# A change to a kernel

A Trainium2 kernel in raw Bass. Each change is traced through the code before it is run; then its result is given, and at the end why.

## The inputs

The reference program's inputs, by name, type and shape:

~~~text
x: float32 [16, 256, 320]
ctx_2048: float32 [16, 256, 512]
fside_S_0: float32 [256]
L0_xattn_Wq: float32 [320, 320]
L0_xattn_Wk: float32 [512, 320]
L0_xattn_Wv: float32 [512, 320]
L0_xattn_Wk_ip: float32 [512, 320]
L0_xattn_Wv_ip: float32 [512, 320]
L0_xattn_Wout: float32 [320, 320]
L0_xattn_bout: float32 [320]
L1_xattn_W_q: float32 [320, 320]
L1_xattn_W_k: float32 [512, 320]
L1_xattn_W_v: float32 [512, 320]
L1_xattn_W_k_ip: float32 [512, 320]
L1_xattn_W_v_ip: float32 [512, 320]
L1_xattn_W_out: float32 [320, 320]
L1_xattn_b_out: float32 [320]
~~~

## The kernel

This version passes the check below. Parts that the changes do not touch are left out, as marked.

~~~python
from contextlib import ExitStack
import concourse.bass as bass
from concourse import mybir
F32 = mybir.dt.float32
F32R = mybir.dt.float32r
I32 = mybir.dt.int32
ALU = mybir.AluOpType
ACT = mybir.ActivationFunctionType
AX = mybir.AxisListType
B, S, C, CD, H, D = 16, 256, 320, 512, 20, 16
T = 256
HG = 4
NGRP = H // HG
SLOT = 32
CK, CC = 112, (0, 112, 208)
TWICE = 3 * CK - C
CO, TWICE_O = (0, 112, 209), 3 * CK - C - 1
MT = [(0, 112), (112, 112), (224, 96)]
OF_GROUP = ((0,), (0, 1), (1,), (1, 2), (2,))
KC = CD // 128
Q_PARTS = (0, 1, 0)
K_PARTS = (0, 0, 1)
KQ, KM = 65, 65
STACKS = 2 * len(Q_PARTS)
LEAD, ROWS = 11, 2
SCALE = float(D) ** -0.5
EPS = 1e-12
ROOT_STEPS, ROOT_SEED = 12, float(0x5f3759df)
NP = 8
S1, G1 = B * H, B * NGRP
T0, T1 = -2 * H, 2 * S1 + 4 * H
NT0, NI0, NV0, TRK0 = 77, T - 77, D + 1, KM + 4
NT, NI, NV, TRK1 = T - 4, 4, D + 6, KM + 2
N2 = NT - 128
NIP = B * NI
NS, NZ = 4, 6
AT0 = dict(q=(-9, -5, -1), k=(-8, -4, 0), spill=(-7, -3, 1), x_in=-22, xts=-14, c_in=-15, cts=-1, tl=2, norm=3, g0=3, tpt=4,
           sem=6, v=(10, 14, 18), xb_in=53, pv_out=HG + 2, sum_in=46, rec=48, rs_out=50, rows_in=(52, 54, 56), mul=(54, 56, 58), hi=(55, 57, 59), lo=(56, 58, 60), om=(64, 67), y=(65, 68), yt=(72, 73), out=69, out_t=74)
AT1 = dict(q=(0, 4, 9), k=(1, 5, 10), spill=(2, 6, 11), x_in=-22, xts=-9, c_in=-15, ctn=-4, cts=-2, v=(6, 8), gr=(12, 13), gl=(13, 14),
           kbd=9, scm=17, vip_in=38, vip=46, cmb=48, rs=((48, 49, 50, 51, 52, 53), (48, 49, 50, 51, 52, 53)), inv=56, f0=60, f2=61, sub=64, tx=65, sum=68, f1=71,
           ptt=72, hst=(74, 76), htl=(75, 77), om=(78, 82), y=(79, 83), out=84, xb_in=66)
NORM, ONCE = -9, -6
ROOTS = tuple(range(2 * H, 2 * H + 32, 4))
FILL0, WV0, WO0 = 4 - H, (-7 - H, -3 - H), -8
WQ_IN, WQ_HI, WQ_LO = S1 - 39, S1 - 35, S1 - 34
WK_IN, WK_HI, WK_LO = S1 - 38, S1 - 33, S1 - 32
WV_IN, WV_HI, WV_LO = S1 - 28, S1 - 24, S1 - 23
WO_IN, WO_HI, WO_LO = S1 + 28, S1 + 32, S1 + 33
MASKS_IN, SMALL, PADS, SEL_IN = S1 - 21, S1 - 19, S1 - 30, S1 - 16
ONES_OF = (S1 - 18, S1 + 2)
def of0(t, off):
    b, r = divmod(t - off, H)
    return b + 1 if r == 0 and 0 <= b + 1 < B else None
def of1(t, off):
    return of0(t - S1, off)
def both(t, off0, off1):
    return [b for b in (of0(t, off0), None if of1(t, off1) is None else B + of1(t, off1)) if b is not None]
def due_group(t, off, lo=0, hi=2 * G1):
    g, r = divmod(t - off, HG)
    return g if r == 0 and lo <= g < hi else None
def stacked(b):
    return 16 * STACKS * b + (16 if b > B else 0)
def mrows(g):
    return 16 * (g // 2 + 1)
class Ring:
    def __init__(self, banks):
        self.banks, self.freed, self.until, self.bank = banks, [None] * len(banks), [T0] * len(banks), {}
    def take(self, key, freed, until, among):
        n = min(range(among), key=lambda i: self.until[i])
        free, self.freed[n], self.until[n] = self.freed[n], freed, until
        self.bank[key] = self.banks[n]
        return self.bank[key], free
def product(e, out, pairs):
    for n, (lhs, rhs) in enumerate(pairs):
        ins = e.matmul(out, lhs, rhs, start=(n == 0), stop=(n == len(pairs) - 1))
    return ins
def product3(e, out, lhs, rhs, cut_l, cut_r, chunks):
    return product(e, out, [(cut_l(lhs[i], c), cut_r(rhs[j], c)) for c in range(chunks) for i, j in ((0, 0), (1, 0), (0, 1))])
def semaphores(nc, ctx, names):
    return {n: ctx.enter_context(nc.semaphore("s_" + n)) for n in names.split()}
def whole(w_dr):
    return w_dr.rearrange("(k p) n -> p k n", p=128)
def build(nc, ctx, a, parts_h, sel_h, rows_h, vall, pv_h, sums_h, x1, x1_t, out):
    def tiles(stack):
        def sb(name, shape, dt=F32):
            return stack.enter_context(nc.sbuf_tensor(name, shape, dt))
        def pair(name, shape):
            return sb(name + "H", shape, F32R), sb(name + "L", shape, F32R)
        return sb, pair
    with ExitStack() as raw:
        sb, _ = tiles(raw)
        WQR, WKR, WVR, WOR = ([sb(f"{n}R{i}", [128, k, C]) for i in range(2)] for n, k in (("WQ", 3), ("WK", KC), ("WV", KC), ("WO", 3)))
    sb, pair = tiles(ctx)
    WQ, WK, WV, WO = pair("WQ", [128, 3, C]), pair("WK", [128, KC, C]), pair("WV", [128, KC, C]), pair("WO", [128, 3, C])
    IDENT, MASK, HALF = sb("IDENT", [128, 128]), sb("MASK", [128, 2]), sb("HALF", [128, 8])
    XT, XTS = sb("XT", [128, 3, S]), pair("XTS", [128, 3, S])
    CT, CTS = sb("CT", [128, KC, T]), pair("CTS", [128, KC, T])
    QKF, PARTS = sb("QKF", [128, 3, 2 * S]), sb("PARTS", [128, 3, 2, 2 * S], F32R)
    QS, KS = sb("QS", [TRK0, H, S], F32R), sb("KS", [TRK0, H, T], F32R)
    MX, MN, NH = sb("MX", [128, 2, 2, 2 * HG]), sb("MN", [128, 2, 2, 4 * HG], F32R), sb("NH", [128, 2, 8 * HG])
    P, PVS = sb("P", [128, NP, 2 * S]), sb("PVS", [128, 2 * S])
    HS, HT, XB = sb("HS", [128, 2, C + 1]), pair("HT", [128, 3, S]), sb("XB", [128, 2, C])
    VB = sb("VB", [128, 2, 2, H, SLOT])
    KIP, RN = sb("KIP", [128, 3, NIP]), sb("RN", [128, 2, NIP])
    ZS = [sb(f"ZS{k}", [128, S]) for k in range(3)]
    with ExitStack() as first:
        sb, pair = tiles(first)
        with ExitStack() as raw:
            WVIR = [raw.enter_context(nc.sbuf_tensor(f"WVIR{i}", [128, KC, C], F32)) for i in range(2)]
        WVI = pair("WVI", [128, KC, C])
        VA, TA, ST = sb("VA", [NT0, 2, H, SLOT]), sb("TA", [128, 2, 2 * S]), sb("ST", [128, 2, 2 * S])
        SN, TMP = sb("SN", [128, 2, 2, NI0]), sb("TMP", [128, 2, 2, NI0])
        G0, TP, TPT, TPM = sb("G0", [NT0, T]), sb("TP", [128, 2, NT0]), sb("TPT", [NT0, S]), sb("TPM", [128, 4, 2])
        sb("in_on1", [128, 1392])
        SUMS, MASKR = sb("SUMS", [80, 2, 128]), sb("MASKR", [80, 128])
        OT, RB = sb("OT", [CK, 2, 2 * S]), sb("RB", [CK, 2, 2 * S])
        YT, IPONE = sb("YT", [128, 3, S]), sb("IPONE", [128, H])
    with ExitStack() as second:
        sb, pair = tiles(second)
        PH, KMASK, KBD = sb("PH", [128, NS, 2 * S], F32R), sb("KMASK", [128, 8, 4]), sb("KBD", [128, 3, 8, 4])
        VMASK, E21 = sb("VMASK", [80, C]), sb("E21", [128, SLOT])
        sb("in_wvi", [128, 32])
        SC, RZ = sb("SC", [128, 3, 2, 80]), sb("RZ", [128, 2, H])
        sb("in_va", [128, 118])
        VIP = sb("VIP", [80, 2, C + 1])
        PM, ZP = sb("PM", [128, 2, 2 * S]), sb("ZP", [128, 2, 2 * S])
        GH, GL = sb("GH", [128, 2, 3, 128], F32R), sb("GL", [128, 2, 3, 128], F32R)
# ... lines 128 to 130 left out
        PT, FM = sb("PT", [80, S]), sb("FM", [128, 3, 2, H])
    ZS += [PVS[:, S:2 * S]]
    def bank(name):
        return ctx.enter_context(nc.psum_tensor(name, [128, 512], F32))
    NAT = [bank(f"NAT{k}") for k in range(2)]
    TR = [bank(f"TR{k}") for k in range(2)]
    PV = bank("PV")
    ring = Ring([bank(f"MISC{k}") for k in range(2)] + [bank("GP")])
    GP = ring.banks[2]
    def take(key, freed, t, slots=None):
        return ring.take(key, freed, t + (slots or (1.3 if t < S1 else 0.8)), 3 if t < S1 - 2 else 2)
    flat = P[:, :, :].rearrange("p r n -> p (r n)")
    ki_raw, vi_raw = (flat[:, n:n + KC * C].rearrange("p (k n) -> p k n", n=C) for n in (0, KC * C))
    CIP, SQ = (flat[:, n:n + KC * NIP].rearrange("p (k n) -> p k n", n=NIP) for n in (2 * KC * C, 2 * KC * C + KC * NIP))
    ONES, VALL = flat[:, 3072:3200], flat[0:NIP, 3200:3200 + C]
# ... lines 146 to 151 left out
    FILLS, PV_OUTS = 8, HG * 16
    block = ctx.enter_context(nc.Block())
    def of_v(b):
        return 3 * min(b, B) + 2 * max(b - B, 0)
    def of_ht(b, i):
        return 3 * b + 3 if b < B else 3 * B + 2 * (b - B) + i + 1
    def heads_of(b):
        return ON1[:, b % 2, :, :].rearrange("p a (h s) -> p a h s", s=NV)
    def tr_free(e, s):
        if s >= 2:
            e.wait_ge(q["sum"] if s - 2 < S1 else q["exp"], s - 1)
    def root_step(e, b, n):
        z, y, w = NRM[:, 0, :, :], NRM[:, 1, :, :], NRM[:, 2, :, :]
        if n == 0:
            if b == 0:
                e.wait_ge(q["ht_lo"], 3 * B)
                e.wait_ge(q["pv"], G1)
            e.wait_ge(q["on"], NGRP * (b + 1))
            e.tensor_scalar(z, heads_of(b)[:, :, :, D + 5], 1e-30, None, ALU.max).then_inc(q["nrm"], 1)
            return
# ... lines 172 to 182 left out
    def parts_low(e, b, m):
        mn, w = MT[m][1], S + T if b < B else S + NT
        e.tensor_tensor(PARTS[0:mn, m, 1, 0:w], QKF[0:mn, m, 0:w], PARTS[0:mn, m, 0, 0:w].bitcast(F32), ALU.subtract).then_inc(q["qk_lo"], 1)
    @block.tensor
    def _(e):
        for t in range(T0, T1):
            g = due_group(t, HG + 5, G1)
            if g is not None:
                k, free = take(("on", g), (q["on"], g - G1 + 1), t, 0.5)
                e.wait_ge(*free)
                e.wait_ge(q["pvs"], g + 1)
                for i in range(2):
                    ins = e.transpose(k[:, i * 128:(i + 1) * 128], PVS[:, i * 128:(i + 1) * 128], IDENT[:, :])
                ins.then_inc(q["ont"], 1)
            b = of0(t, AT0["sem"])
# ... lines 198 to 314 left out
            for i, off in enumerate(AT1["hst"]):
                b = of1(t, off)
                if b is not None:
                    k, free = take(("hst", B + b, i), (q["ht_lo"], of_ht(B + b, i)), t, 1.4)
                    e.wait_ge(*free)
                    if i == 0:
                        e.wait_ge(q["tx"], b + 1)
                        e.wait_ge(q["pt"], b + 1)
                        e.wait_ge(q["vip"], b + 1)
                    for c, c0 in enumerate(CO):
                        e.matmul(k[0:CK, c * 128:(c + 1) * 128], HS[:, i, c0:c0 + CK], IDENT[:, :], start=True, stop=False, is_transpose=True)
                        ins = e.matmul(k[0:CK, c * 128:(c + 1) * 128], VIP[:, b % 2, c0:c0 + CK], PT[:, i * 128:(i + 1) * 128], start=False, stop=True)
                    ins.then_inc(q["hst"], 1)
            for i in range(2):
                for b in both(t, AT0["om"][i], AT1["om"][i]):
# ... lines 330 to 333 left out
                    if i == 0 and b == B:
                        e.wait_ge(q["w1_lo"], 4)
                    e.wait_ge(q["ht_lo"], of_ht(b, i))
                    product3(e, k[:, 0:C], HT, WO, lambda x, c: x[0:CK, c, i * 128:(i + 1) * 128],
                             lambda w, c: w[0:CK, c, :], 3).then_inc(q["om"], 1)
            for i, off in enumerate(AT0["yt"]):
                b = of0(t, off)
                if b is not None:
# ... lines 342 to 344 left out
                    for c, c0 in enumerate(CC):
                        ins = e.transpose(k[0:CK, c * 128:(c + 1) * 128], XB[:, i, c0:c0 + CK], IDENT[:, :])
                    ins.then_inc(q["yt"], 1)
            for m in range(3):
                for b in both(t, AT0["q"][m], AT1["q"][m]):
# ... lines 350 to 415 left out
            if b is not None:
                k, free = take(("scm", b), (q["sc"], b + 1), t)
                e.wait_ge(*free)
                e.wait_ge(q["kbd"], 2 * (b + 1))
                e.wait_ge(q["qk_f"], 3 * (B + b + 1))
                for i in range(2):
                    for m, (_, mn) in enumerate(MT):
                        w = mn // 4
                        ins = e.matmul(k[:, i * 80 + m * 28:i * 80 + m * 28 + w], QKF[0:mn, m, i * 128:(i + 1) * 128],
                                       KBD[0:mn, m, 0:w // 4, :], start=True, stop=True)
                ins.then_inc(q["scm"], 1)
            if t == NORM:
                k, free = take("rnm", (q["rn"], 1), t)
# ... lines 429 to 437 left out
                    ins = product(e, k[0:mn, m * NIP:(m + 1) * NIP], [(ki_raw[:, c, m0:m0 + mn], CIP[:, c, :]) for c in range(KC)])
                ins.then_inc(q["once"], 1)
                k, free = take("vall", (q["once_s"], 3), t)
                e.wait_ge(*free)
                product(e, k[0:NIP, 0:C], [(CIP[:, c, :], vi_raw[:, c, :]) for c in range(KC)]).then_inc(q["once"], 1)
    @block.scalar
    def _(e):
        e.wait_ge(q["w_q"], 48)
        e.wait_ge(q["clear"], 1)
        e.copy(WQ[0][0:CK, :, :], WQR[1][0:CK, :, :]).then_inc(q["w_hi"], 1)
        e.wait_ge(q["x_in"], 48)
        for c in range(3):
            e.copy(XTS[0][0:CK, c, :], XT[0:CK, c, :]).then_inc(q["xt_hi"], 1)
        for t in range(T0, T1):
            g = due_group(t, HG + 5, G1)
            if g is not None:
                b, hg = divmod(g - G1, NGRP)
                if b == 1 and hg == 0:
                    e.wait_ge(q["ht_lo"], 3 * B)
                    e.wait_ge(q["rs_out"], 16 * B)
                if b >= 2 and hg == 0:
                    e.wait_ge(q["tx"], b - 1)
                e.wait_ge(q["ont"], g - G1 + 1)
                e.copy(heads_of(b)[:, :, HG * hg:HG * hg + HG, :],
                       ring.bank["on", g][:, 0:256].rearrange("p (v h s) -> p v h s", v=2, s=SLOT)[:, :, :, 0:NV]).then_inc(q["on"], 1)
            for c, off in enumerate(AT0["hi"]):
                b = of0(t, off)
                if b is not None:
                    n, w = 3 * b + c, CK - c // 2
                    if c == 0:
                        if b:
                            e.wait_ge(q["om"], 2 * b)
                        else:
                            e.wait_ge(q["fill"], FILLS)
                    e.wait_ge(q["num"], 2 * n + 2)
                    e.copy(HT[0][0:w, c, :], OT[0:w, n % 2, 0:S]).then_inc(q["ht_hi"], 1)
            b = of0(t, AT0["sem"])
            if b is not None:
                if b >= 2:
                    e.wait_ge(q["mx"], H * (b - 1))
                    e.wait_ge(q["sum"], H * (b - 1))
                e.wait_ge(q["snm"], b + 1)
                e.copy(SN[:, b % 2, :, :], ring.bank["sn", b][:, 0:2 * NI0].rearrange("p (a t) -> p a t", a=2)).then_inc(q["sn"], 1)
                e.wait_ge(q["stm"], b + 1)
                e.copy(ST[:, b % 2, :], ring.bank["st", b][:, :]).then_inc(q["st"], 1)
            s = t
            if 0 <= s < 2 * S1:
# ... lines 485 to 488 left out
                if s >= NP and s % HG == 0:
                    e.wait_ge(q["pv"], (s - NP) // HG + 1)
                if s < S1:
                    e.wait_ge(q["sum"], s + 1)
                    e.activation(P[:, s % NP, :], TA[:, s % 2, :], ACT.Exp, scale=SCALE).then_inc(q["exp"], 1)
                else:
# ... lines 495 to 500 left out
            for off, lo, hi, width in ((HG + 1, 0, G1, 2 * S), (HG + 3, G1, 2 * G1, S)):
                g = due_group(t, off, lo, hi)
                if g is not None:
                    if 0 < g <= G1:
                        e.wait_ge(q["pv_out"], PV_OUTS * g)
                    elif g:
                        e.wait_ge(q["ont"], g - G1)
                    e.wait_ge(q["pv"], g + 1)
                    e.copy(PVS[:, 0:width], PV[:, 0:width]).then_inc(q["pvs"], 1)
            for m in range(3):
                for b in both(t, AT0["k"][m], AT1["k"][m]):
                    mn, k, w = MT[m][1], ring.bank["qk", b, m], S + T if b < B else S + NT
                    if b and m == 0:
# ... lines 514 to 516 left out
                        else:
                            e.wait_ge(q["scm"], b - B)
                    if b:
                        e.wait_ge(q[f"spilled{m}"], 32 * b)
# ... lines 521 to 530 left out
            if b is not None:
                if b == 0:
                    e.wait_ge(q["store_t"], 48 * B)
                else:
                    e.wait_ge(q["hst"], 2 * b)
                e.wait_ge(q["ptt"], b + 1)
                e.copy(PT[:, :], ring.bank["ptt", b][0:80, 0:S]).then_inc(q["pt"], 1)
            for i in range(2):
                b = of1(t, AT1["hst"][i])
                if b is not None:
                    e.wait_ge(q["om"], 2 * (B + b - 1) + i + 1)
                    e.wait_ge(q["hst"], 2 * b + i + 1)
                    e.copy(HT[0][0:CK, :, i * 128:(i + 1) * 128],
                           ring.bank["hst", B + b, i][0:CK, 0:384].rearrange("p (c q) -> p c q", c=3)).then_inc(q["ht_hi"], 1)
            for i, off in enumerate(AT0["yt"]):
                b = of0(t, off)
                if b is not None:
                    if b and i == 0:
                        e.wait_ge(q["store_t"], 48 * b)
                    e.wait_ge(q["yt"], 2 * b + i + 1)
                    e.copy(YT[0:CK, :, i * 128:(i + 1) * 128],
                           ring.bank["yt", b, i][0:CK, 0:384].rearrange("p (c q) -> p c q", c=3)).then_inc(q["yts"], 1)
            b = of1(t, AT1["scm"])
            if b is not None:
                if b == 0:
                    e.wait_ge(q["pv"], G1 - NGRP)
                if b >= 3:
                    e.wait_ge(q["fu"], 8 * (b - 3) + 2)
                e.wait_ge(q["scm"], b + 1)
                e.mul(SC[:, b % 3, :, :], ring.bank["scm", b][:, 0:160].rearrange("p (a n) -> p a n", a=2), SCALE).then_inc(q["sc"], 1)
            for c in range(3):
                for b in both(t, AT0["xts"] + c, AT1["xts"] + c):
# ... lines 563 to 591 left out
            if b is not None:
                e.wait_ge(*((q["stm"], b) if b else (q["g0z"], 1)))
                e.wait_ge(q["g0"], b + 1)
                e.mul(G0[:, NT0:T], ring.bank["g0", b][0:NT0, 0:NI0], 0.5).then_inc(q["g0s"], 1)
            b = of0(t, AT0["tpt"])
            if b is not None:
                e.wait_ge(q["tpt"], b + 1)
                e.copy(TPT[:, :], ring.bank["tpt", b][0:NT0, 0:S]).then_inc(q["tpts"], 1)
            for n, off in enumerate(AT0["v"]):
                b = of0(t, off)
                if b is not None:
# ... lines 603 to 606 left out
                    if b >= 2 and n == 0:
                        e.wait_ge(q["pv"], NGRP * (b - 1))
                    e.wait_ge(q["vm"], 3 * b + n + 1)
                    src = ring.bank["v", b, n][0:w_n, 0:C].rearrange("p (h d) -> p h d", d=D)
                    if n == 1:
                        e.mul(dst, src, IPONE[:, 0:1]).then_inc(q["v"], 1)
                    else:
                        e.copy(dst, src).then_inc(q["v"], 1)
# ... lines 615 to 625 left out
            for n, off in enumerate(AT1["gr"]):
                b = of1(t, off)
                if b is not None:
# ... lines 629 to 637 left out
                    if n == 0:
                        e.copy(GH[:, p, 0, :], k[:, 0:128]).then_inc(q["gh"], 1)
                        e.mul(GH[:, p, 1, 0:N2], k[:, 128:NT], 2.0).then_inc(q["gh"], 1)
                    else:
                        e.copy(GH[0:N2, p, 2, 0:N2], k[0:N2, 0:N2]).then_inc(q["gh"], 1)
# ... lines 643 to 673 left out
    def _(e):
        e.memset(WQR[1][0:TWICE, 2, :], 0.0).then_inc(q["clear"], 1)
        e.memset(WOR[1][0:TWICE_O, 2, :], 0.0).then_inc(q["clear"], 1)
        e.wait_ge(q["w_hi"], 1)
        e.tensor_tensor(WQ[1][0:CK, :, :], WQR[1][0:CK, :, :], WQ[0][0:CK, :, :].bitcast(F32), ALU.subtract).then_inc(q["w_lo"], 1)
# ... lines 679 to 683 left out
        for t in range(T0, T1):
# ... lines 685 to 701 left out
            for c, off in enumerate(AT0["lo"]):
                b = of0(t, off)
                if b is not None:
                    n, w = 3 * b + c, CK - c // 2
                    if b and c == 0:
                        e.wait_ge(q["om"], 2 * b)
                    e.wait_ge(q["ht_hi"], n + 1)
                    e.tensor_tensor(HT[1][0:w, c, :], OT[0:w, n % 2, 0:S], HT[0][0:w, c, :].bitcast(F32), ALU.subtract).then_inc(q["ht_lo"], 1)
            for i in range(2):
                b = of1(t, AT1["htl"][i])
                if b is not None:
                    b += B
                    e.wait_ge(q["om"], 2 * (b - 1) + i + 1)
                    e.wait_ge(q["ht_hi"], of_ht(b, i))
                    e.tensor_tensor(HT[1][0:CK, :, i * 128:(i + 1) * 128],
                                    ring.bank["hst", b, i][0:CK, 0:384].rearrange("p (c q) -> p c q", c=3),
                                    HT[0][0:CK, :, i * 128:(i + 1) * 128].bitcast(F32), ALU.subtract).then_inc(q["ht_lo"], 1)
            for i in range(2):
                for b in both(t, AT0["y"][i], AT1["y"][i]):
                    if i == 0:
                        e.wait_ge(q["xn_in"], 16 * (b + 1))
                    e.wait_ge(q["om"], 2 * b + i + 1)
                    e.tensor_tensor(XB[:, i, :], ring.bank["om", b, i][:, 0:C], XB[:, i, :], ALU.add).then_inc(q["y"], 1)
            s = t + LEAD
            if 0 <= s < 2 * S1:
# ... lines 727 to 770 left out
            if b is not None:
                if b == 0:
                    e.wait_ge(q["pv"], G1)
                else:
                    e.wait_ge(q["tx"], b)
                e.wait_ge(q["on"], NGRP * (b + 1))
                e.reciprocal(RZ[:, :, :], heads_of(b)[:, :, :, D]).then_inc(q["cmb"], 1)
            F = [FU[:, k, :, :].rearrange("p a (h n) -> p a h n", n=4) for k in range(5)]
            b = of1(t, AT1["inv"])
            if b is not None:
                e.wait_ge(q["nrm"], ROOT_STEPS * (b + 1))
                e.wait_ge(q["cmb"], 2 * b + 1)
                e.scalar_tensor_tensor(NRM[:, 3, :, :], RZ[:, :, :], 1.0 / EPS, NRM[:, 1, :, :], ALU.mult, ALU.min).then_inc(q["cmb"], 1)
            b = of1(t, AT1["f0"])
            if b is not None:
                e.wait_ge(q["cmb"], 2 * b + 2)
                if b:
                    e.wait_ge(q["ptt"], b)
                e.tensor_tensor(F[0], heads_of(b)[:, :, :, D + 1:D + 5], NRM[:, 3, :, :].unsqueeze(3).broadcast_to([128, 2, H, 4]),
                                ALU.mult).then_inc(q["fu"], 1)
            b = of1(t, AT1["f2"])
            if b is not None:
                if b == 0:
                    e.wait_ge(q["store_t"], 48 * B)
                e.wait_ge(q["sc"], b + 1)
                e.wait_ge(q["fu"], 8 * b + 1)
                e.tensor_tensor(FU[:, 2, :, :], FU[:, 0, :, :], SC[:, b % 3, :, :], ALU.add).then_inc(q["fu"], 1)
                e.wait_ge(q["fu"], 8 * b + 2)
                e.tensor_reduce(FM[:, 0, :, :], F[2], AX.X, ALU.max).then_inc(q["fu"], 1)
            b = of1(t, AT1["sub"])
            if b is not None:
                if b:
                    e.wait_ge(q["fexp"], b)
                e.wait_ge(q["fu"], 8 * b + 3)
                e.tensor_tensor(F[3], F[2], FM[:, 0, :, :].unsqueeze(3).broadcast_to([128, 2, H, 4]), ALU.subtract).then_inc(q["fu"], 1)
            b = of1(t, AT1["sum"])
            if b is not None:
                e.wait_ge(q["fexp"], b + 1)
                e.tensor_reduce(FM[:, 1, :, :], F[4], AX.X, ALU.add).then_inc(q["fu"], 1)
                e.wait_ge(q["fu"], 8 * b + 5)
                e.reciprocal(FM[:, 2, :, :], FM[:, 1, :, :]).then_inc(q["fu"], 1)
            b = of1(t, AT1["f1"])
# ... lines 813 to 818 left out
            if b is not None:
                if b:
                    e.wait_ge(q["hst"], 2 * b)
                e.tensor_tensor(HS[:, :, 0:C].rearrange("p a (h d) -> p a h d", d=D), heads_of(b)[:, :, :, 0:D],
                                RZ[:, :, :].unsqueeze(3).broadcast_to([128, 2, H, D]), ALU.mult).then_inc(q["tx"], 1)
            b = of1(t, AT1["kbd"])
            if b is not None:
# ... lines 826 to 829 left out
                if b:
                    e.wait_ge(q["scm"], b)
                own = KIP[:, :, NI * b:NI * b + NI]
                e.tensor_tensor(KBD[0:112, 0:2, :, :], KMASK[0:112, :, :].unsqueeze(1).broadcast_to([112, 2, 8, 4]),
                                own[0:112, 0:2, :].unsqueeze(2).broadcast_to([112, 2, 8, 4]), ALU.mult).then_inc(q["kbd"], 1)
                e.tensor_tensor(KBD[0:96, 2, :, :], KMASK[0:96, :, :], own[0:96, 2, :].unsqueeze(1).broadcast_to([96, 8, 4]),
                                ALU.mult).then_inc(q["kbd"], 1)
            b = of1(t, AT1["ctn"])
            if b is not None:
# ... lines 839 to 844 left out
            if 0 <= s < S1:
# ... lines 846 to 850 left out
                e.wait_ge(q["tr"], s + 1)
                e.tensor_tensor(TA[:, s % 2, :], TR[s % 2][:, :], ST[:, b % 2, :], ALU.add).then_inc(q["sum"], 1)
            s = t - 2 - S1
            if 0 <= s < S1:
# ... lines 855 to 871 left out
            if b is not None:
                if b == 0:
                    e.wait_ge(q["w_rest"], 4 * 16)
                e.wait_ge(q["sum_in"], 16 * (b + 1))
                if b:
                    e.wait_ge(q["rs_out"], 16 * b)
                e.reciprocal(SUMS[:, 1, :], SUMS[:, 0, :]).then_inc(q["rec"], 1)
                e.wait_ge(q["rec"], 2 * b + 1)
                e.tensor_tensor(SUMS[:, 1, :], SUMS[:, 1, :], MASKR[:, :], ALU.mult).then_inc(q["rec"], 1)
            b = of0(t, AT0["tl"])
            if b is not None:
# ... lines 883 to 896 left out
            if t == FILL0:
                e.wait_ge(q["fill0"], 2)
                e.memset(VA[:, :, :, D:D + 1], 1.0).then_inc(q["fill"], 1)
                e.wait_ge(q["w_rest"], 4 * 16)
                e.tensor_copy(VB[:, :, 0, :, D], IPONE[:, :].unsqueeze(1).broadcast_to([128, 2, H])).then_inc(q["fill"], 1)
                e.memset(VB[:, :, 1, :, D:D + 1], 1.0).then_inc(q["fill"], 1)
                e.memset(HS[:, :, C:C + 1], 1.0).then_inc(q["fill"], 1)
# ... lines 904 to 924 left out
            for p, slot in enumerate(ONES_OF):
                if t == slot:
                    e.wait_ge(q["pv"], G1 - NGRP + NGRP * p)
                    e.memset(VB[:, p, 0, :, D:D + 1], 1.0).then_inc(q["vfix"], 1)
                    e.memset(VB[96:128, p, 1, :, 0:D + 1], 0.0).then_inc(q["vfix"], 1)
# ... lines 930 to 938 left out
    def _(e):
# ... lines 940 to 942 left out
        for t in range(T0, T1):
            s = t - 2 - S1
            if 0 <= s < S1:
                if s == 0:
                    e.wait_ge(q["stm"], B)
                if s == NZ - 1:
                    e.wait_ge(q["pv_out"], PV_OUTS * G1)
                if s >= NZ:
                    e.wait_ge(q["pv"], G1 + (s - NZ) // HG + 1)
                e.wait_ge(q["zp"], s + 1)
                e.tensor_tensor(ZS[s % NZ][:, :], ZP[:, s % 2, 0:S], ZP[:, s % 2, S:2 * S], ALU.add).then_inc(q["zs"], 1)
# ... lines 954 to 959 left out
            for c, off in enumerate(AT0["mul"]):
                b = of0(t, off)
                if b is not None:
                    n, w = 3 * b + c, CK - c // 2
                    o = OT[0:w, n % 2, :]
                    e.wait_ge(q[f"rows_in{n % 2}"], 32 * (n // 2 + 1))
                    e.tensor_tensor(o, o, RB[0:w, n % 2, :], ALU.mult).then_inc(q["num"], 1)
                    e.wait_ge(q["num"], 2 * n + 1)
                    e.tensor_tensor(o[:, 0:S], o[:, 0:S], o[:, S:2 * S], ALU.add).then_inc(q["num"], 1)
# ... lines 969 to 984 left out
            if b is not None:
                e.wait_ge(q["vip_in"], 16 * (b + 1))
                e.tensor_tensor(VIP[:, b % 2, 0:C], VIP[:, b % 2, 0:C], VMASK[:, :], ALU.mult).then_inc(q["vip"], 1)
            if t == NORM:
                e.wait_ge(q["w_cip"], 16)
# ... lines 990 to 998 left out
            if t == WO_IN:
                e.wait_ge(q["om"], 2 * B)
                e.memset(WOR[1][0:TWICE_O, 2, :], 0.0).then_inc(q["clear1"], 1)
            if t == WQ_LO:
                e.wait_ge(q["w1_hi"], 1)
# ... lines 1004 to 1023 left out
            if t == S1 + 3:
                e.wait_ge(q["pv"], G1)
                e.memset(VIP[:, :, C:C + 1], 0.0).then_inc(q["ready"], 1)
    @block.sync
    def _(e):
        def load_x(b):
            for c, c0 in enumerate(CC):
                src = a["x_t"][b, c0:c0 + CK, :] if b < B else x1_t[b - B, c0:c0 + CK, :]
                e.dma_start(XT[0:CK, c, :], src).then_inc(q["x_in"], 16)
        def load_ctx(b):
            e.dma_start(CT[:, :, :], a["ctx_t"][b % B].rearrange("(k q) t -> q k t", q=128)).then_inc(q["c_in"], 16)
        def load_rows(dst, w, sem):
            for c, c0 in enumerate(CC):
                e.dma_start(dst[TWICE * (c // 2):CK, c, :], w[c0 + TWICE * (c // 2):c0 + CK, :]).then_inc(sem, 16)
        def load_out(dst, w, bias, sem):
            for c, c0 in enumerate(CC):
                e.dma_start(dst[TWICE_O * (c // 2):CK - c // 2, c, :], w[c0 + TWICE * (c // 2):c0 + CK, :]).then_inc(sem, 16)
            e.dma_start(dst[CK - 1:CK, 2, :], bias).then_inc(sem, 16)
        def spill(b, m):
            m0, mn = MT[m]
            e.wait_ge(q["qk_lo"], 3 * b + m + 1)
            for i in range(2):
                e.dma_start(parts_h[b % 2, i, :, m0:m0 + mn, :].rearrange("j r t -> r j t"),
                            PARTS[0:mn, m, :, i * S:(i + 1) * S].bitcast(F32)).then_inc(q[f"spilled{m}"], 16)
        def stack(b, hg):
            h0, h1 = HG * hg, HG * hg + HG
            for r in range(len(Q_PARTS)):
                for i, dst, parts in ((0, QS, Q_PARTS), (1, KS, K_PARTS)):
                    e.dma_start(dst[16 * r:16 * r + 16, h0:h1, :].bitcast(F32),
                                parts_h[b % 2, i, parts[r], D * h0:D * h1, :].rearrange("(h d) t -> d h t", d=D)).then_inc(q[f"stack{hg}"], 16)
        load_rows(WQR[1], a["L0_xattn_Wq"], q["w_q"])
        load_x(0)
# ... lines 1056 to 1072 left out
        e.wait_ge(q["sel_h"], 32)
        e.dma_start(KS[KM:TRK0, :, :].bitcast(F32), sel_h[0:4, :].unsqueeze(1).broadcast_to([4, H, T])).then_inc(q["sel"], 16)
        e.wait_ge(q["clear"], 3)
        e.wait_ge(q["clear_q"], 1)
        for t in range(T0, T1):
# ... lines 1078 to 1084 left out
            if g is not None:
                hg, n = g % NGRP, 2 if g < G1 else 1
                e.wait_ge(q[f"mxw{g % 2}"], mrows(g))
                e.dma_start(QS[KM:KM + 2 * n, HG * hg:HG * hg + HG, :].bitcast(F32),
                            rows_h[g % 2].rearrange("(part grp c) q -> part grp (c q)", part=2, grp=2)[:, 0:n, :]
                            .rearrange("part grp q -> (part grp) q") if n == 2 else
                            rows_h[g % 2].rearrange("(part grp c) q -> part grp (c q)", part=2, grp=2)[:, 0, :]).then_inc(q[f"mrow{g % 2}"], 16)
            g = due_group(t, -4 * HG)
            if g is not None:
                b, hg = divmod(g, NGRP)
                for m in OF_GROUP[hg]:
                    e.wait_ge(q[f"spilled{m}"], 32 * (b + 1))
                if b:
                    e.wait_ge(q["tr"], HG * (g - NGRP) + HG)
                stack(b, hg)
                if b == B:
                    e.dma_start(KS[KM:TRK1, HG * hg:HG * hg + HG, :].bitcast(F32),
                                sel_h[4:6, :].unsqueeze(1).broadcast_to([2, HG, T])).then_inc(q[f"stack{hg}"], 16)
            g = due_group(t, AT0["pv_out"], 0, G1)
            if g is not None:
                b, hg = divmod(g, NGRP)
                if b >= 2 and hg == 0:
                    e.wait_ge(q["ht_lo"], 3 * (b - 1))
                e.wait_ge(q["pvs"], g + 1)
                for j in range(HG):
                    e.dma_start(pv_h[b % 2, HG * hg + j], PVS[SLOT * j:SLOT * j + D + 1, :]).then_inc(q["pv_out"], 16)
            b = of0(t, AT0["sum_in"])
            if b is not None:
                e.wait_ge(q["pv_out"], PV_OUTS * NGRP * (b + 1))
                if b:
                    e.wait_ge(q["rec"], 2 * b)
                e.dma_start(SUMS[:, 0, :], pv_h[b % 2, :, D, :].rearrange("h (k n) -> h k n", k=4)).then_inc(q["sum_in"], 16)
            b = of0(t, AT0["rs_out"])
            if b is not None:
                e.wait_ge(q["rec"], 2 * b + 2)
                e.dma_start(sums_h[b % 2], SUMS[:, 1, :]).then_inc(q["rs_out"], 16)
            for c, off in enumerate(AT0["rows_in"]):
                b = of0(t, off)
                if b is not None:
                    n, h0, h1, p0 = 3 * b + c, (0, 7, 14)[c], (7, 14, H)[c], (0, 0, TWICE_O)[c]
                    rows = D * (h1 - h0)
                    if n >= 2:
                        e.wait_ge(q["ht_lo"], n - 1)
                    if c == 0:
                        e.wait_ge(q["rs_out"], 16 * (b + 1))
                    e.dma_start(OT[p0:p0 + rows, n % 2, :], pv_h[b % 2, h0:h1, 0:D, :]).then_inc(q[f"rows_in{n % 2}"], 16)
                    e.dma_start(RB[p0:p0 + rows, n % 2, :], sums_h[b % 2, 4 * h0:4 * h1, :].rearrange("(h k) n -> h (k n)", k=4).unsqueeze(1)
                                .broadcast_to([h1 - h0, D, 2 * S])).then_inc(q[f"rows_in{n % 2}"], 16)
            for m in range(3):
                for b in both(t, AT0["spill"][m], AT1["spill"][m]):
                    if b >= 2:
                        for hg in (g for g in range(NGRP) if m in OF_GROUP[g]):
                            e.wait_ge(q[f"stack{hg}"], stacked(b - 1))
                    spill(b, m)
            if t == ONCE:
                e.wait_ge(q["once_s"], 3)
                e.dma_start(vall, VALL).then_inc(q["vall_out"], 16)
            b = of1(t, AT1["vip_in"])
            if b is not None:
                if b < 2:
                    e.wait_ge(q["ready"], 4)
                if b:
                    e.wait_ge(q["vip"], b)
                if b >= 2:
                    e.wait_ge(q["hst"], 2 * (b - 1))
                e.dma_start(VIP[:, b % 2, 0:C], vall[NI * b:NI * b + NI, :].unsqueeze(0).broadcast_to([H, NI, C])).then_inc(q["vip_in"], 16)
            b = of0(t, AT0["xb_in"])
            if b is not None:
                if b:
                    e.wait_ge(q["store"], 16 * b)
                    e.wait_ge(q["yt"], 2 * b)
                e.dma_start(XB[:, :, :], a["x"][b].rearrange("(a q) c -> q a c", q=128)).then_inc(q["xn_in"], 16)
            b = of1(t, AT1["xb_in"])
            if b is not None:
                e.wait_ge(q["store"], 16 * (B + b))
                if b == 0:
                    e.wait_ge(q["yt"], 2 * B)
                e.dma_start(XB[:, :, :], x1[b].rearrange("(a q) c -> q a c", q=128)).then_inc(q["xn_in"], 16)
            b = of0(t, AT0["out"])
            if b is not None:
                e.wait_ge(q["y"], 2 * b + 2)
                e.dma_start(x1[b].rearrange("(a q) c -> q a c", q=128), XB[:, :, :]).then_inc(q["store"], 16)
            b = of1(t, AT1["out"])
            if b is not None:
                e.wait_ge(q["y"], 2 * (B + b) + 2)
                e.dma_start(out[b].rearrange("(a q) c -> q a c", q=128), XB[:, :, :]).then_inc(q["store"], 16)
            b = of0(t, AT0["out_t"])
            if b is not None:
                e.wait_ge(q["yts"], 2 * b + 2)
                for c, c0 in enumerate(CC):
                    e.dma_start(x1_t[b, c0 + TWICE * (c // 2):c0 + CK, :], YT[TWICE * (c // 2):CK, c, :]).then_inc(q["store_t"], 16)
            b = of0(t, AT0["x_in"])
            if b is not None and b > 1:
                e.wait_ge(q["xt_lo"], 3 * b)
                load_x(b)
            b = of1(t, AT1["x_in"])
            if b is not None:
                e.wait_ge(q["xt_lo"], 3 * (B + b))
                e.wait_ge(q["store_t"], 48 * min(b + 12, B))
                load_x(B + b)
            b = of0(t, AT0["c_in"])
            if b:
                e.wait_ge(q["ct_lo"], b)
                e.wait_ge(q["g0"], b)
                load_ctx(b)
            b = of1(t, AT1["c_in"])
            if b is not None:
                e.wait_ge(q["ct_lo"], B + b)
                if b == 0:
                    e.wait_ge(q["g0"], B)
                load_ctx(B + b)
            if t == WQ_IN:
                e.wait_ge(q["qk"], 3 * B)
                load_rows(WQR[1], a["L1_xattn_W_q"], q["w1_q"])
            if t == WK_IN:
                e.dma_start(WKR[1][:, :, :], whole(a["L1_xattn_W_k"])).then_inc(q["w1_k"], 16)
            if t == WV_IN:
                e.wait_ge(q["vm"], 3 * B - 2)
                e.dma_start(WVR[1][:, :, :], whole(a["L1_xattn_W_v"])).then_inc(q["w1_v"], 16)
            if t == MASKS_IN:
                e.wait_ge(q["vm"], 3 * B)
                e.dma_start(KMASK[:, :, :], a["kmask"]).then_inc(q["w1_m"], 16)
                e.dma_start(VMASK[:, :], a["vmask"]).then_inc(q["w1_m"], 16)
            if t == WO_IN:
                e.wait_ge(q["om"], 2 * B)
                load_out(WOR[1], a["L1_xattn_W_out"], a["bias1"], q["w1_o"])
        e.wait_ge(q["store"], 32 * B)
        e.wait_ge(q["store_t"], 48 * B)
        for hg in range(NGRP):
            e.wait_ge(q[f"stack{hg}"], stacked(2 * B))
def program(nc, a, out):
    x1 = nc.dram_tensor("x1", (B, S, C), F32, kind="Internal").ap()
    x1_t = nc.dram_tensor("x1_t", (B, C, S), F32, kind="Internal").ap()
    parts = nc.dram_tensor("qk_parts", (2, 2, 2, C, S), F32, kind="Internal").ap()
    sel = nc.dram_tensor("row_sel", (6, T), F32, kind="Internal").ap()
    rows = nc.dram_tensor("max_rows", (2, 32, 128), F32, kind="Internal").ap()
    vall = nc.dram_tensor("v_ip", (B * 4, C), F32, kind="Internal").ap()
    pv = nc.dram_tensor("head_rows", (2, H, D + 1, 2 * S), F32, kind="Internal").ap()
    sums = nc.dram_tensor("head_sums", (2, 4 * H, 128), F32, kind="Internal").ap()
    with ExitStack() as ctx:
        build(nc, ctx, a, parts, sel, rows, vall, pv, sums, x1, x1_t, out)
def kernel(**inputs):
    import numpy as np
    import concourse.bacc as _bacc
    from concourse.bass_utils import run_bass_kernel_spmd as _run
    arr = {k: np.ascontiguousarray(v) for k, v in inputs.items()}
    ctx2048 = arr.pop("ctx_2048")
    arr["x_t"] = np.ascontiguousarray(arr["x"].transpose(0, 2, 1))
    arr["ctx_t"] = np.ascontiguousarray(ctx2048.transpose(0, 2, 1))
    arr["ctx_ip_t"] = np.ascontiguousarray(ctx2048[:, -4:, :].transpose(2, 0, 1).reshape(CD, B * 4))
    arr["bias0"] = np.ascontiguousarray(arr.pop("L0_xattn_bout").reshape(1, C))
    arr["bias1"] = np.ascontiguousarray(arr.pop("L1_xattn_b_out").reshape(1, C))
    arr["ident"] = np.eye(128, dtype=np.float32)
    for n, nt in ((0, 77), (1, T - 4)):
        s = np.zeros((2, 2 - n, T), np.float32)
        s[:, 0, :nt] = 1
# ... lines 1241 to 1244 left out
    arr["mask_rows"] = np.ascontiguousarray(np.tile(np.concatenate([np.ones((2, 128), np.float32), arr["fside_S_0"].reshape(2, 128)]), (H, 1)))
# ... lines 1246 to 1251 left out
    for name, v in arr.items():
        arrays[f"in_{name}"] = v
        args[name] = nc.dram_tensor(f"in_{name}", v.shape, mybir.dt.from_np(v.dtype), kind="ExternalInput").ap()
    out = nc.dram_tensor("out_0", (B, S, C), F32, kind="ExternalOutput").ap()
# ... lines 1256 to 1259 left out
~~~

## The check

Each version is built for the chip and then run in the instruction-level simulator with its race detector on. The run must end, and the outputs must be finite and agree with the reference within bounds. A version can fail by a data race, a semaphore race, a deadlock, NaN or inf, wrong values, a read of memory that it has not written, or a refusal by the build. The simulator fills memory that was never written with NaN and refuses most reads of bytes that still belong to an earlier tile. The race detector takes semaphore waits and drains, with what follows from them, as order. Queue order serves between TensorE's matmuls and transposes, except in the row-tile case below; on another engine it does not order a compute instruction's write after an earlier compute instruction's read, whatever the distance. It also counts as data races, when nothing orders them, two engines on one PSUM bank and 32-partition quadrant, reads included; two matmuls from different row tiles of one tiling mode into one bank and quadrant; and two Pool instructions in which different Q7 cores both read or both write the same 16 partitions, the cores being counted from each operand's start partition. A wait on an engine's compute instruction covers its earlier compute instructions. Most reads of SBUF or PSUM bytes last written under another tensor's name are refused, padding included.

## Change 1, to the kernel above

~~~diff
--- before.py
+++ after.py
@@ -35,9 +35,11 @@
 NIP = B * NI
 NS, NZ = 4, 6
 AT0 = dict(q=(-9, -5, -1), k=(-8, -4, 0), spill=(-7, -3, 1), x_in=-22, xts=-14, c_in=-15, cts=-1, tl=2, norm=3, g0=3, tpt=4,
-           sem=6, v=(10, 14, 18), xb_in=53, pv_out=HG + 2, sum_in=46, rec=48, rs_out=50, rows_in=(52, 54, 56), mul=(54, 56, 58), hi=(55, 57, 59), lo=(56, 58, 60), om=(64, 67), y=(65, 68), yt=(72, 73), out=69, out_t=74)
+           sem=6, v=(10, 14, 18), xb_in=65,
+           sum_in=46, rec=50, rs_out=52, rows_in=(56, 57, 64), mul=(60, 61, 68), hi=(62, 63, 70), lo=(63, 64, 71),
+           om=(74, 77), y=(75, 78), yt=(82, 83), out=79, out_t=84)
 AT1 = dict(q=(0, 4, 9), k=(1, 5, 10), spill=(2, 6, 11), x_in=-22, xts=-9, c_in=-15, ctn=-4, cts=-2, v=(6, 8), gr=(12, 13), gl=(13, 14),
-           kbd=9, scm=17, vip_in=38, vip=46, cmb=48, rs=((48, 49, 50, 51, 52, 53), (48, 49, 50, 51, 52, 53)), inv=56, f0=60, f2=61, sub=64, tx=65, sum=68, f1=71,
+           kbd=9, scm=17, vip_in=38, vip=46, cmb=48, rs=((51, 52, 53, 54, 55, 56), (51, 52, 53, 54, 55, 56)), inv=57, f0=60, f2=61, sub=64, tx=65, sum=68, f1=71,
            ptt=72, hst=(74, 76), htl=(75, 77), om=(78, 82), y=(79, 83), out=84, xb_in=66)
 NORM, ONCE = -9, -6
 ROOTS = tuple(range(2 * H, 2 * H + 32, 4))
@@ -45,7 +47,7 @@
 WQ_IN, WQ_HI, WQ_LO = S1 - 39, S1 - 35, S1 - 34
 WK_IN, WK_HI, WK_LO = S1 - 38, S1 - 33, S1 - 32
 WV_IN, WV_HI, WV_LO = S1 - 28, S1 - 24, S1 - 23
-WO_IN, WO_HI, WO_LO = S1 + 28, S1 + 32, S1 + 33
+WO_IN, WO_HI, WO_LO = S1 + 36, S1 + 41, S1 + 42
 MASKS_IN, SMALL, PADS, SEL_IN = S1 - 21, S1 - 19, S1 - 30, S1 - 16
 ONES_OF = (S1 - 18, S1 + 2)
 def of0(t, off):
@@ -453,13 +455,32 @@
             if g is not None:
                 b, hg = divmod(g - G1, NGRP)
                 if b == 1 and hg == 0:
-                    e.wait_ge(q["ht_lo"], 3 * B)
                     e.wait_ge(q["rs_out"], 16 * B)
                 if b >= 2 and hg == 0:
                     e.wait_ge(q["tx"], b - 1)
                 e.wait_ge(q["ont"], g - G1 + 1)
                 e.copy(heads_of(b)[:, :, HG * hg:HG * hg + HG, :],
                        ring.bank["on", g][:, 0:256].rearrange("p (v h s) -> p v h s", v=2, s=SLOT)[:, :, :, 0:NV]).then_inc(q["on"], 1)
+            g = due_group(t, HG + 2, 0, G1)
+            if g is not None:
+                b, hg = divmod(g, NGRP)
+                if b >= 3 and hg == 0:
+                    e.wait_ge(q["ht_lo"], 3 * (b - 2))
+                e.wait_ge(q["pvs"], g + 1)
+                for j in range(HG):
+                    e.dma_start(pv_h[b % 3, HG * hg + j], PVS[SLOT * j:SLOT * j + D + 1, :]).then_inc(q["pv_out"], 16)
+            for c, off in enumerate(AT0["rows_in"]):
+                b = of0(t, off)
+                if b is not None:
+                    n, h0, h1, p0 = 3 * b + c, (0, 7, 14)[c], (7, 14, H)[c], (0, 0, TWICE_O)[c]
+                    rows = D * (h1 - h0)
+                    if n >= 2:
+                        e.wait_ge(q["ht_lo"], n - 1)
+                    if c == 0:
+                        e.wait_ge(q["rs_out"], 16 * (b + 1))
+                    e.dma_start(OT[p0:p0 + rows, n % 2, :], pv_h[b % 3, h0:h1, 0:D, :]).then_inc(q[f"rows_in{n % 2}"], 16)
+                    e.dma_start(RB[p0:p0 + rows, n % 2, :], sums_h[b % 2, 4 * h0:4 * h1, :].rearrange("(h k) n -> h (k n)", k=4).unsqueeze(1)
+                                .broadcast_to([h1 - h0, D, 2 * S])).then_inc(q[f"rows_in{n % 2}"], 16)
             for c, off in enumerate(AT0["hi"]):
                 b = of0(t, off)
                 if b is not None:
@@ -790,8 +811,6 @@
                                 ALU.mult).then_inc(q["fu"], 1)
             b = of1(t, AT1["f2"])
             if b is not None:
-                if b == 0:
-                    e.wait_ge(q["store_t"], 48 * B)
                 e.wait_ge(q["sc"], b + 1)
                 e.wait_ge(q["fu"], 8 * b + 1)
                 e.tensor_tensor(FU[:, 2, :, :], FU[:, 0, :, :], SC[:, b % 3, :, :], ALU.add).then_inc(q["fu"], 1)
@@ -1100,36 +1119,16 @@
                 if b == B:
                     e.dma_start(KS[KM:TRK1, HG * hg:HG * hg + HG, :].bitcast(F32),
                                 sel_h[4:6, :].unsqueeze(1).broadcast_to([2, HG, T])).then_inc(q[f"stack{hg}"], 16)
-            g = due_group(t, AT0["pv_out"], 0, G1)
-            if g is not None:
-                b, hg = divmod(g, NGRP)
-                if b >= 2 and hg == 0:
-                    e.wait_ge(q["ht_lo"], 3 * (b - 1))
-                e.wait_ge(q["pvs"], g + 1)
-                for j in range(HG):
-                    e.dma_start(pv_h[b % 2, HG * hg + j], PVS[SLOT * j:SLOT * j + D + 1, :]).then_inc(q["pv_out"], 16)
             b = of0(t, AT0["sum_in"])
             if b is not None:
                 e.wait_ge(q["pv_out"], PV_OUTS * NGRP * (b + 1))
                 if b:
                     e.wait_ge(q["rec"], 2 * b)
-                e.dma_start(SUMS[:, 0, :], pv_h[b % 2, :, D, :].rearrange("h (k n) -> h k n", k=4)).then_inc(q["sum_in"], 16)
+                e.dma_start(SUMS[:, 0, :], pv_h[b % 3, :, D, :].rearrange("h (k n) -> h k n", k=4)).then_inc(q["sum_in"], 16)
             b = of0(t, AT0["rs_out"])
             if b is not None:
                 e.wait_ge(q["rec"], 2 * b + 2)
                 e.dma_start(sums_h[b % 2], SUMS[:, 1, :]).then_inc(q["rs_out"], 16)
-            for c, off in enumerate(AT0["rows_in"]):
-                b = of0(t, off)
-                if b is not None:
-                    n, h0, h1, p0 = 3 * b + c, (0, 7, 14)[c], (7, 14, H)[c], (0, 0, TWICE_O)[c]
-                    rows = D * (h1 - h0)
-                    if n >= 2:
-                        e.wait_ge(q["ht_lo"], n - 1)
-                    if c == 0:
-                        e.wait_ge(q["rs_out"], 16 * (b + 1))
-                    e.dma_start(OT[p0:p0 + rows, n % 2, :], pv_h[b % 2, h0:h1, 0:D, :]).then_inc(q[f"rows_in{n % 2}"], 16)
-                    e.dma_start(RB[p0:p0 + rows, n % 2, :], sums_h[b % 2, 4 * h0:4 * h1, :].rearrange("(h k) n -> h (k n)", k=4).unsqueeze(1)
-                                .broadcast_to([h1 - h0, D, 2 * S])).then_inc(q[f"rows_in{n % 2}"], 16)
             for m in range(3):
                 for b in both(t, AT0["spill"][m], AT1["spill"][m]):
                     if b >= 2:
@@ -1180,7 +1179,7 @@
             b = of1(t, AT1["x_in"])
             if b is not None:
                 e.wait_ge(q["xt_lo"], 3 * (B + b))
-                e.wait_ge(q["store_t"], 48 * min(b + 12, B))
+                e.wait_ge(q["store_t"], 48 * min(b + 11, B))
                 load_x(B + b)
             b = of0(t, AT0["c_in"])
             if b:
@@ -1219,7 +1218,7 @@
     sel = nc.dram_tensor("row_sel", (6, T), F32, kind="Internal").ap()
     rows = nc.dram_tensor("max_rows", (2, 32, 128), F32, kind="Internal").ap()
     vall = nc.dram_tensor("v_ip", (B * 4, C), F32, kind="Internal").ap()
-    pv = nc.dram_tensor("head_rows", (2, H, D + 1, 2 * S), F32, kind="Internal").ap()
+    pv = nc.dram_tensor("head_rows", (3, H, D + 1, 2 * S), F32, kind="Internal").ap()
     sums = nc.dram_tensor("head_sums", (2, 4 * H, 128), F32, kind="Internal").ap()
     with ExitStack() as ctx:
         build(nc, ctx, a, parts, sel, rows, vall, pv, sums, x1, x1_t, out)
~~~

### Trace

1. Hunks in order.
   - AT0: `xb_in` 65, `rec` 50, `rs_out` 52, `rows_in` (56, 57, 64), `mul` (60, 61, 68), `hi`, `lo`, `om`, `y`, `yt`, `out` and `out_t` later. `pv_out` is dropped.
   - AT1: `rs` 51 to 56, `inv` 57.
   - WO_IN, WO_HI, WO_LO: S1+36, +41, +42.
   - Scalar: the `on` copy loses its `ht_lo` wait at b == 1. It gains the PVS to `pv_h[b % 3]` DMAs and the OT/RB loads.
   - Vector: `f2` loses its `store_t` wait.
   - Sync: both moved blocks are gone, and `sum_in` reads `pv_h[b % 3]`.
   - `x_in`: `min(b + 11, B)`.
   - DRAM `head_rows`: 3 slots.

2. Slots. `of0` gives t = off + 20(b-1), and `of1` adds 320. Batch b of layer 0 has last PVS DMA 20b+22, sum_in 20b+26, rec 20b+30, rs_out 20b+32, rows_in 20b+36/37/44, mul 20b+40/41/48, hi 20b+42/43/50, lo 20b+43/44/51, om 20b+54/57. Each producer precedes its consumer. The dropped key `pv_out` has no remaining printed use.

3. Is PVS safe? The copy of g is at t = 4g+5, with its DMAs at 4g+6 after `e.wait_ge(q["pvs"], g + 1)`. The next copy, at 4g+9, has `e.wait_ge(q["pv_out"], PV_OUTS * g)`. For g = 1 that is 64 = 4 DMAs of 16. For g = 80 (G1) it is 5120, with the last DMAs at 322 and the copy at 327. The four DMAs of a group finish before the next group increments, so no count mixes. ScalarE is an HWDGE issuer, and the transfers neither cast nor transpose.

4. Is `pv_h` reused too early? b = 3 waits `ht_lo` 3, so all of batch 0 is consumed. b = 15 waits 39, covering batches 0 to 12. The `lo` chain covers mul, the loads, rs_out, rec and sum_in, so both readers of the slot have ended. At t = 66 for b = 3 the needed `lo` was at 51, so there is no cycle.

5. Does `sums_h` still have two safe slots? The old `pv_out` wait `3 * (b - 1)` also protected `sums_h[b % 2]`, and the new one reaches only batch b-3. For b = 2, rs_out at 72 overwrites slot 0, read by batch 0's RB loads, the last issued at 44. ScalarE executes `hi` of n = 2 at t = 50, with `e.wait_ge(q["num"], 6)`; Pool reached that count only after `rows_in0` reached 64. ScalarE issues group 14's DMAs at 62, after that wait. Sync waits `pv_out` 960 before sum_in, then rec, then rs_out. The order is therefore carried by an executed wait plus a DMA completion. For b = 15, `hi` of n = 41 is at 310 and the last PVS DMA at 322. The missing protection is replaced.

6. OT/RB slots. n = 0 and 1 start fresh. n = 2 waits `ht_lo` 1 at t = 44, and `lo` of n = 0 is at 43. n = 3 waits 2 at 56, n = 4 waits 3 at 57 (lo at 51). n = 47 waits 46 at 344, and `lo` of n = 45 is at 343. n and n+2 share a semaphore but are separated by that wait, so `32 * (n // 2 + 1)` cannot be met early. ScalarE at t needs only VectorE at t-1.

7. XB and YT. xb_in of b is at 20b+45; it needs out of b-1 at 20b+39 and yt of b-1 at 20b+43. y is at 20b+55/58. yts at 20b+62 needs out_t of b-1 at 20b+44. Layer 1 xb_in is at 366, after the last out at 359 and last yt at 363.

8. `x_in` for layer 1 batch b is at 278+20b and waits for b+11 batches stored. Batch b+10's out_t is at 20b+264. The load needs only batch b, which is covered. For b = 5 and up all 16 are needed: last out_t 364, load at 378.

9. WO. The last layer 0 om is at 77+280 = 357, but WO_IN is t = 356 on sync and Pool, one slot early. Is that a cycle? Both wait `om` 32. TensorE at 357 needs HT (`ht_lo` 48, VectorE at 351) and a ring bank. Pool at 356 has already issued the ZS of index 354. The ZS of 355 comes at 357, for a PV group whose copy is at 359. The PV and row-maximum placement is left out, so full slack is not provable. The copy slots moving from HG+1 to HG+3 suggest PV at 359. No printed edge closes a loop. WOR[1] is loaded only after om 32, and layer 1's om at 378 waits `w1_lo` 4.

10. `rs` starts at 351, where `root_step` waits `ht_lo` 48, and the last `lo` is also at 351. If the step ran on VectorE before `lo`, it would block itself. The calling lines are left out. On Pool, or later in VectorE's slot, it passes; `inv` at 357 follows step 356.

11. Does the lost `ht_lo` wait expose OT? Copy of b = 1 is at 349, before lo n = 47. Widths per partition in floats: first region reaches about 7994 at `in_on1`, SUMS 9386, MASKR 9642, OT 9770, RB 10794, YT 11818. In the second region GL ends at 7424. ON1 is 2 x 2 x 440 = 1760. Its declaration is left out. Filler 1392 + 256 + 128 = 1776 nearly equals 1760, which fits ON1 ending before OT, over SUMS and MASKR. The kept `rs_out` 16B wait covers those: it follows the last rec. A placement reaching OT would race, but is not shown.

12. Does the lost `store_t` wait in `f2` expose YT? f2 is at 361, YT is read by DMA at 364. FU 800, ON1 1760, NRM 160, PT 256 and FM 120 after 7424 end at 10520, or near 11100 with ON1 pushed against OT. Both stay below 11818. FU and FM over OT or RB are ordered by `root_step`'s `ht_lo` 48, through `nrm` and `cmb`.

13. Ring. om now falls at 14 and 17 modulo 20, yt at 2 and 3. In layer 1, t = 357 takes on, om and scm with two banks; on is freed by ScalarE's copy in that same slot, before its scm read. y at 358 frees om. Some take lines are left out, but each printed consumer needs only earlier TensorE work.

14. Weighing: the riskiest new access is rs_out's write of `sums_h[b % 2]`, closed by ScalarE's `num` wait ahead of the last PVS DMAs. Residual risk lies in the unseen ON1 placement and `root_step` call site. The forecast is a pass.

Verdict before the run: it passes the check (chance of passing: 77 in 100).

### Result

The version passed the check. It also gave the right result on a Trainium2 chip.

## Why change 1 passed

A near version deadlocked:

~~~text
DeadlockException: Deadlock detected!
simulate(): machine quiescent with 21 timeline(s) still parked — deadlock:
  Core 0: SP waits for PL, PL waits for DVE, DVE waits for SP.
  Core 0: SP is stuck at I-32591 (DMACopy, kernel.py:1067): s_qk_lo (Sem135) is 57 
~~~

From that version to this one:

~~~diff
--- before.py
+++ after.py
@@ -812,6 +812,4 @@
             b = of1(t, AT1["f2"])
             if b is not None:
-                if b == 0:
-                    e.wait_ge(q["store_t"], 48 * B)
                 e.wait_ge(q["sc"], b + 1)
                 e.wait_ge(q["fu"], 8 * b + 1)
~~~

The easiest place to break was VectorE's `f2` block. Before the change it held `e.wait_ge(q["store_t"], 48 * B)` for b == 0, at t = 361. In the kernel above the last `out_t` slot was 74 + 280 = 354, so Sync had issued those stores first. The change moves `out_t` to 84, that is t = 364.

The near version kept the wait. Its message has `s_qk_lo` at 57, which is 3 * 19. The spill with b = 19, m = 0 at t = 362 needs 58 through `e.wait_ge(q["qk_lo"], 3 * b + m + 1)`. So Sync stands at 362, before the stores of 364; Pool, which the message puts behind VectorE, cannot supply the low part; and VectorE stands at 361 waiting for those stores. Which wait holds Pool is not printed. The rule comes from the code and the message: an in-order engine cannot supply an increment that lies behind a wait depending on it.

Removing the two lines breaks that cycle. By step 12's widths they guarded none of YT's bytes, read by the `out_t` DMAs: both placements there stay below YT. The race detector found no unordered overlap; the exact placement of FU and FM is left out. ScalarE keeps two `store_t` waits. The one for `48 * B` is at the PT copy, whose slot line is left out; AT1's `ptt=72` would put it at t = 372, after 364. The one at the YT copy, for `48 * b`, needs only the stores of the batch before.

The trace in hindsight. The forecast was right. Step 12 decided the removed wait, but only from the side of a race: it set f2 at 361 against YT's read at 364 and never said that keeping the wait would deadlock. Step 14 named `sums_h[b % 2]` as the riskiest access; step 5 closes it soundly, yet the near run shows the tighter point was `store_t`. Steps 9 to 13 leaned on left-out lines, step 11 and step 12 on a guessed placement of ON1, FU and FM. The result settles, for the simulator, the WO_IN slot, the `root_step` call at 351, the ring and the OT and YT overlaps. The chip run gave the right values.

To carry over. When a change delays a DMA on an in-order queue, compare its new slot with every wait on its semaphore, and check whether the queue must first pass a wait fed, directly or through another engine, by the waiting engine. If such a wait is removed, check separately which bytes it protected.
